# Padding of the expert row buffer in DRAM, and rescaling of the stored routing score, in a raw-Bass attention and mixture-of-experts layer

A Trainium2 kernel in raw Bass, reviewed for correctness before it was run.

## The reference

~~~python
import numpy as np
import jax
import jax.numpy as jnp
def _softmax(x, axis=-1):
    return jax.nn.softmax(x, axis=axis)
def _gelu(x):
    return jax.nn.gelu(x, approximate=True)
def _silu(x):
    return jax.nn.silu(x)
def _sigmoid(x):
    return jax.nn.sigmoid(x)
def _layernorm(x, axis=-1, eps=1e-05):
    m = jnp.mean(x, axis=axis, keepdims=True)
    v = jnp.var(x, axis=axis, keepdims=True)
    return (x - m) / jnp.sqrt(v + eps)
def _scatter_add(tgt, idx, src, axis=0):
    return tgt.at[idx].add(src)
def _segment_sum(src, seg, n):
    return jax.ops.segment_sum(src, seg, n)
kernel_name = 'mk_seq_preln_d1_jaxref_r8_f16ede'
def setup_inputs(seed: int=0):
    np.random.seed(seed)
    _w = jnp.asarray
    def _L0_attn_setup():
        import jax, jax.numpy as jnp
        import numpy as np
        D_MODEL = 256
        N_HEADS = 16
        HEAD_DIM = D_MODEL // N_HEADS
        SCALE = HEAD_DIM ** (-0.5)
        key = jax.random.key(seed)
        ks = jax.random.split(key, 9)
        B, L, D = (4, 512, D_MODEL)
        s = 1.0 / np.sqrt(D)
        inp = {'x': jax.random.normal(ks[0], (B, L, D), dtype=jnp.float32)}
        inp['Wq'] = jax.random.normal(ks[1], (D, D), dtype=jnp.float32) * s
        inp['bq'] = jnp.zeros((D,), dtype=jnp.float32)
        inp['Wk'] = jax.random.normal(ks[2], (D, D), dtype=jnp.float32) * s
        inp['bk'] = jnp.zeros((D,), dtype=jnp.float32)
        inp['Wv'] = jax.random.normal(ks[3], (D, D), dtype=jnp.float32) * s
        inp['bv'] = jnp.zeros((D,), dtype=jnp.float32)
        inp['Wo'] = jax.random.normal(ks[4], (D, D), dtype=jnp.float32) * s
        inp['bo'] = jnp.zeros((D,), dtype=jnp.float32)
        return inp
    _L0_attn_in = _L0_attn_setup()
    def _L0_ffn_setup():
        import jax, jax.numpy as jnp
        import numpy as np
        B, S, H = (4, 256, 256)
        INTER = 512
        E = 8
        TOPK = 2
        SHARED_I = INTER * 2
        def moe_forward(hidden_states, router_w, w1, w2, w_gate, w_up, w_down):
            b, s, h = hidden_states.shape
            x = hidden_states.reshape(-1, h)
            T = x.shape[0]
            logits = x @ router_w
            top_logits, top_indices = jax.lax.top_k(logits, TOPK)
            scores = jax.nn.softmax(top_logits, axis=-1)
            flat_idx = top_indices.reshape(-1)
            sorted_pos = jnp.argsort(flat_idx, stable=True)
            permuted = x[sorted_pos // TOPK]
            expert_ids = flat_idx[sorted_pos]
            out = jnp.zeros((T * TOPK, h), x.dtype)
            for e in range(E):
                mask = (expert_ids == e)[:, None]
                f1 = permuted * mask @ w1[e]
                g, u = jnp.split(f1, 2, axis=-1)
                act = jax.nn.silu(g) * u
                out = out + jnp.where(mask, act @ w2[e], 0.0)
            unperm = jnp.zeros_like(out).at[sorted_pos].set(out)
            combined = (unperm.reshape(T, TOPK, h) * scores[..., None]).sum(axis=1)
            shared = jax.nn.silu(x @ w_gate) * (x @ w_up) @ w_down
            return (combined + shared).reshape(b, s, h)
        key = jax.random.key(seed)
        ks = jax.random.split(key, 7)
        s = 0.02
        return {'hidden_states': jax.random.normal(ks[0], (B, S, H), jnp.float32), 'router_w': jax.random.normal(ks[1], (H, E), jnp.float32) * s, 'w1': jax.random.normal(ks[2], (E, H, 2 * INTER), jnp.float32) * s, 'w2': jax.random.normal(ks[3], (E, INTER, H), jnp.float32) * s, 'w_gate': jax.random.normal(ks[4], (H, SHARED_I), jnp.float32) * s, 'w_up': jax.random.normal(ks[5], (H, SHARED_I), jnp.float32) * s, 'w_down': jax.random.normal(ks[6], (SHARED_I, H), jnp.float32) * s}
    _L0_ffn_in = _L0_ffn_setup()
    _d = {'L0_attn_x': _L0_attn_in['x'], 'L0_attn_Wq': _L0_attn_in['Wq'], 'L0_attn_bq': _L0_attn_in['bq'], 'L0_attn_Wk': _L0_attn_in['Wk'], 'L0_attn_bk': _L0_attn_in['bk'], 'L0_attn_Wv': _L0_attn_in['Wv'], 'L0_attn_bv': _L0_attn_in['bv'], 'L0_attn_Wo': _L0_attn_in['Wo'], 'L0_attn_bo': _L0_attn_in['bo'], 'L0_ffn_router_w': _L0_ffn_in['router_w'], 'L0_ffn_w1': _L0_ffn_in['w1'], 'L0_ffn_w2': _L0_ffn_in['w2'], 'L0_ffn_w_gate': _L0_ffn_in['w_gate'], 'L0_ffn_w_up': _L0_ffn_in['w_up'], 'L0_ffn_w_down': _L0_ffn_in['w_down']}
    _x0 = _d['L0_attn_x']
    _d['L0_attn_x'] = jax.random.normal(jax.random.fold_in(jax.random.key(seed), 1), (8, 256, 256), dtype=_x0.dtype)
    del _x0
    return _d
def reference(L0_attn_x, L0_attn_Wq, L0_attn_bq, L0_attn_Wk, L0_attn_bk, L0_attn_Wv, L0_attn_bv, L0_attn_Wo, L0_attn_bo, L0_ffn_router_w, L0_ffn_w1, L0_ffn_w2, L0_ffn_w_gate, L0_ffn_w_up, L0_ffn_w_down):
    def _L0_attn_ref(x, Wq, bq, Wk, bk, Wv, bv, Wo, bo):
        import jax, jax.numpy as jnp
        import numpy as np
        D_MODEL = 256
        N_HEADS = 16
        HEAD_DIM = D_MODEL // N_HEADS
        SCALE = HEAD_DIM ** (-0.5)
        B, L, D = x.shape
        H, Hd = (N_HEADS, HEAD_DIM)
        q = jnp.einsum('bld,ed->ble', x, Wq) + bq
        k = jnp.einsum('bld,ed->ble', x, Wk) + bk
        v = jnp.einsum('bld,ed->ble', x, Wv) + bv
        phi_q = jax.nn.elu(q) + 1.0
        phi_k = jax.nn.elu(k) + 1.0
        phi_q = phi_q.reshape(B, L, H, Hd)
        phi_k = phi_k.reshape(B, L, H, Hd)
        v = v.reshape(B, L, H, Hd)
        kv_sum = jnp.cumsum(phi_k * v, axis=1)
        context = (phi_q * kv_sum).reshape(B, L, D) * SCALE
        return jnp.einsum('bld,ed->ble', context, Wo) + bo
    def _L0_ffn_ref(hidden_states, router_w, w1, w2, w_gate, w_up, w_down):
        import jax, jax.numpy as jnp
        import numpy as np
        B, S, H = (4, 256, 256)
        INTER = 512
        E = 8
        TOPK = 2
        SHARED_I = INTER * 2
        def moe_forward(hidden_states, router_w, w1, w2, w_gate, w_up, w_down):
            b, s, h = hidden_states.shape
            x = hidden_states.reshape(-1, h)
            T = x.shape[0]
            logits = x @ router_w
            top_logits, top_indices = jax.lax.top_k(logits, TOPK)
            scores = jax.nn.softmax(top_logits, axis=-1)
            flat_idx = top_indices.reshape(-1)
            sorted_pos = jnp.argsort(flat_idx, stable=True)
            permuted = x[sorted_pos // TOPK]
            expert_ids = flat_idx[sorted_pos]
            out = jnp.zeros((T * TOPK, h), x.dtype)
            for e in range(E):
                mask = (expert_ids == e)[:, None]
                f1 = permuted * mask @ w1[e]
                g, u = jnp.split(f1, 2, axis=-1)
                act = jax.nn.silu(g) * u
                out = out + jnp.where(mask, act @ w2[e], 0.0)
            unperm = jnp.zeros_like(out).at[sorted_pos].set(out)
            combined = (unperm.reshape(T, TOPK, h) * scores[..., None]).sum(axis=1)
            shared = jax.nn.silu(x @ w_gate) * (x @ w_up) @ w_down
            return (combined + shared).reshape(b, s, h)
        return moe_forward(hidden_states, router_w, w1, w2, w_gate, w_up, w_down)
    x = L0_attn_x
    x = x + _L0_attn_ref(_layernorm(x, axis=-1), L0_attn_Wq, L0_attn_bq, L0_attn_Wk, L0_attn_bk, L0_attn_Wv, L0_attn_bv, L0_attn_Wo, L0_attn_bo)
    x = x + _L0_ffn_ref(_layernorm(x, axis=-1), L0_ffn_router_w, L0_ffn_w1, L0_ffn_w2, L0_ffn_w_gate, L0_ffn_w_up, L0_ffn_w_down)
    return x
_drawn_inputs = setup_inputs
def setup_inputs(seed=0):
    import zlib
    import numpy as np
    out = dict(_drawn_inputs(seed))
    spreads = {'L0_attn_bq': (0.0, 0.1),
     'L0_attn_bk': (0.0, 0.1),
     'L0_attn_bv': (0.0, 0.1),
     'L0_attn_bo': (0.0, 0.721)}
    factors = {'L0_ffn_router_w': 8.0,
     'L0_ffn_w1': 8.0,
     'L0_ffn_w2': 8.0,
     'L0_ffn_w_gate': 8.0,
     'L0_ffn_w_up': 8.0,
     'L0_ffn_w_down': 8.0}
    for name, (base, spread) in spreads.items():
        noise = np.random.default_rng([zlib.crc32(name.encode()), seed]).standard_normal(out[name].shape)
        drawn = base * np.exp(spread * noise) if base else spread * noise
        out[name] = jnp.asarray(drawn.astype(out[name].dtype))
    for name, factor in factors.items():
        out[name] = (out[name] * factor).astype(out[name].dtype)
    return out
~~~

## The kernel before

This version produced NaN or inf:

~~~text
NonfiniteError: x_rows has 10240 nan elements, 15.625%
~~~

Parts that the change does not touch are left out, as marked.

~~~python
from contextlib import ExitStack
import concourse.bass as bass
from concourse import mybir
ALU = mybir.AluOpType
ACT = mybir.ActivationFunctionType
AX = mybir.AxisListType
F32 = mybir.dt.float32
F16 = mybir.dt.float16
I32 = mybir.dt.int32
U16 = mybir.dt.uint16
U32 = mybir.dt.uint32
P = 128
WS = 64.0
CS = 1.0 / 16.0
EPS = 1e-5
def layer_kernel(nc, x, w_att, w_bias, w_bo, w_shared, w_expert, out):
    B, L, D = x.shape
    NT = B * L // P
    TB = L // P
    KC = D // P
    HEAD_DIM = 16
    SCALE = float(HEAD_DIM) ** -0.5
    E = w_expert.shape[0]
    FS = w_shared.shape[2] // KC
    NP = FS // (2 * P)
    FE = w_expert.shape[2] // (2 * KC + D // P)
    FC = FE // P
    W1 = KC * 2 * FE
    NBLK = (2 * NT * P + E * (P - 1)) // P
    NBP = NBLK + 1
    BIG = 2 * NT * P
    CAP = NT * P + P
    RW = 2 * D + 16
    NX = 4
    NY = 4
    AW = w_att.shape[1]
    xrows = nc.dram_tensor("x_rows", (E * CAP + P, RW), U16, kind="Internal").ap()
# ... lines 38 to 40 left out
    with ExitStack() as ctx:
        def sb(name, shape, dt=F32):
            return ctx.enter_context(nc.sbuf_tensor(name, shape, dt))
        def bank(name):
            return ctx.enter_context(nc.psum_tensor(name, [P, 512], F32))
        def sem(name):
            return ctx.enter_context(nc.semaphore(name))
        wa_h, wa_l = sb("wa_h", [P, AW], F16), sb("wa_l", [P, AW], F16)
        ws_h, ws_l = sb("ws_h", [P, 3, KC * FS], F16), sb("ws_l", [P, 3, KC * FS], F16)
        EW = w_expert.shape[2]
# ... lines 51 to 63 left out
        minus_half = sb("minus_half", [P, TB])
        iota_i = sb("iota_i", [P, NBP], I32)
        iota_f = sb("iota_f", [P, NBP])
        base_i = sb("base_i", [P, E], I32)
        base0 = sb("base0", [P, E])
        row_i = sb("row_i", [P, 1], I32)
        row_f = sb("row_f", [P, 1])
        xs = sb("xs", [P, NT, D])
        bias = sb("bias", [P, 3, KC])
        bias1 = sb("bias1", [P, 2, KC])
# ... lines 74 to 87 left out
        xT1 = sb("xT1", [P, 2 * KC, L], F16)
        rows2 = [sb(f"rows2{n}", [P, TB, RW], F16) for n in range(2)]
        xT2 = [sb(f"xT2{n}", [P, 2 * KC, L], F16) for n in range(2)]
        row_tok = [r[:, :, 2 * D:2 * D + 2].bitcast(I32) for r in rows2]
        row_t = [r[:, :, 2 * D + 2:2 * D + 4].bitcast(F32) for r in rows2]
        row_e = [r[:, :, 2 * D + 4:2 * D + 6].bitcast(F32) for r in rows2]
        work = sb("work", [P, 5, KC, L])
        ek, rk, eq, rq, kvs = (work[:, n, :, :] for n in range(5))
        phik, kv, phiq, cx = ek, rk, eq, rq
        cx_h, cx_l = sb("cx_h", [P, KC, L], F16), sb("cx_l", [P, KC, L], F16)
        sg = [sb(f"sg{n}", [P, 512]) for n in range(2)]
        ab = [sb(f"ab{n}", [P, 512]) for n in range(2)]
        ah = [sb(f"ah{n}", [P, 512], F16) for n in range(NP)]
        al = [sb(f"al{n}", [P, 512], F16) for n in range(NP)]
        bT, bK, bV, bQ, bG, bU, bD, bR = (bank(n) for n in ("bT", "bK", "bV", "bQ", "bG", "bU", "bD", "bR"))
        LG = slice(0, TB * E)
        RK = slice(4 * E, 4 * E + TB * E)
        TT = slice(4 * E + TB * E, 4 * E + (TB + 1) * E)
        logit = sb("logit", [P, TB, E])
        top = sb("top", [P, TB, 8])
        topi = sb("topi", [P, TB, 8], U32)
        dlog = sb("dlog", [P, TB])
        eif = sb("eif", [P, TB, 2])
        oh = sb("oh", [P, TB, 2, E])
        member = sb("member", [P, TB, E], F16)
        bases = [sb(f"base{n}", [P, E]) for n in (1, 2)]
        rank = sb("rank", [P, TB, E])
        pick = sb("pick", [P, TB, 2, E])
        slot = sb("slot", [P, TB, 2])
        slot_u = [sb(f"slot_u{n}", [P, TB, 2], U32) for n in range(2)]
        count, nblk, bend = sb("count", [P, E]), sb("nblk", [P, E]), sb("bend", [P, E])
        cnt_i, blk_i = sb("cnt_i", [P, E], I32), sb("blk_i", [P, E], I32)
        hop, gap = sb("hop", [P, E]), sb("gap", [P, E])
        plan = work[:, 0:2, :, :].rearrange("p a k l -> p (a k l)")
        bcmp, bmul = (plan[:, n * NBP * E:(n + 1) * NBP * E].rearrange("p (b e) -> p b e", e=E) for n in range(2))
        by_blk = [plan[:, n * NBP:(n + 1) * NBP] for n in range(2 * E, 2 * E + 9)]
        bexp, bexp_c, boff, boff_c, last, past, pad_f, sign, score = by_blk
        blk_expert, blk_row = sb("blk_expert", [P, NBP], I32), sb("blk_row", [P, NBP], I32)
        pad_i = sb("pad_i", [P, NBP], I32)
        meta = sb("meta", [P, NBP, 8], U16)
        meta_tok = meta[:, :, 0:2].bitcast(I32)
        meta_t = meta[:, :, 2:4].bitcast(F32)
        meta_e = meta[:, :, 4:6].bitcast(F32)
        dst_row = sb("dst_row", [P, NBP], I32)
        xg = [work[:, 2 + n // 2, n % 2, :].bitcast(F16).rearrange("p (c l) -> p c l", l=P) for n in range(NX)]
        ya = [xn[1 - n // 2][:, n % 2, :] for n in range(NY)]
        names = """x0_in x1_in x_in att_k_in att_k_hi att_k_lo att_in bias_in up_in gate_in down_in ex_in att_hi att_lo sh_hi sh_scaled sh_lo sh_pool_lo ex_hi ex_lo
            const_pool const_dve bias_done out_saved
            ln0 pln ln2_step mv1_done ve2 pow0 pow2 norm1_done norm2_done xn1 xn2 xbo
            t1 h1_done l1_done xT1_in h2_done l2_done xT2_in
            k_ps v_ps q_ps ek_done rk_done eq_done rq_done
            phik_done kv_done kvs_done phiq_done cx_done cxh_done cxl_done wo_ps x1_done
            g_ps u_ps sg_done a_done ah_done al_done d_ps x2_done
            r_ps logit_done top_done topi_done dlog_done eif_done oh_done member_done rank_ps rank_done pick_done slot_done slotu_done base_done
            tok_done t_done e_done rows_clear saved0 saved1
            rt bexp_done pad_done
            xg_in0 xg_in1 xg_in2 xg_in3 sign_done score_done dst_done ta_ps o_ps y_done scattered""".split()
        S = {n: sem(n) for n in names}
        block = ctx.enter_context(nc.Block())
        def product(pe, dst, lhs_h, lhs_l, rhs_h, rhs_l, n, first=True, last=True, lone=False):
            steps = [(lhs_h, rhs_h), (lhs_h, rhs_l), (lhs_l, rhs_h)]
            for s, (a, b) in enumerate(steps):
                for c in range(n):
                    ins = pe.matmul(dst, a(c), b(c), start=first and s == 0 and c == 0,
                                    stop=last and s == 2 and c == n - 1, skip_group_check=lone)
            return ins
        def expert_part(e, j, lo):
            if j < 2:
                half = slice(j * W1 // 2, (j + 1) * W1 // 2)
                return we[:, lo, e, half], stage[:, half]
            return wd[:, e, :, lo, :], stage[:, W1:EW].rearrange("p (c n) -> p c n", n=D)
        SHARED = [(1, 1), (0, 0), (0, 1), (1, 0), (2, 0)]
# ... lines 160 to 168 left out
        def _(sp):
# ... lines 170 to 175 left out
            for m, part_in in ((1, "up_in"), (0, "gate_in"), (2, "down_in")):
                sp.dma_start(stage_sh[:, m * KC * FS:(m + 1) * KC * FS], w_shared[:, m, :]).then_inc(S[part_in], 16)
            sp.dma_start(xs[:, 2 * TB:NT, :].rearrange("p (b t) d -> p b t d", t=TB),
                         x[2:B].rearrange("b (t p) d -> p b t d", p=P)).then_inc(S["x_in"], 16)
            sp.dma_start(stage[:], w_expert[0]).then_inc(S["ex_in"], 16)
# ... lines 181 to 194 left out
            def load_weights(e):
                sp.wait_ge(S["ex_hi"], 3 * e)
                sp.wait_ge(S["ex_lo"], 3 * e)
                sp.dma_start(stage[:], w_expert[e]).then_inc(S["ex_in"], 16)
            def save(i):
                sp.wait_ge(S["x2_done"], i + 1)
                sp.dma_start(outv[i], xs_of(i)).then_inc(S["out_saved"], 16)
            for i in range(B):
                if i >= 2:
                    save(i - 2)
                if i < B - 1:
                    turn1(i + 1)
                turn2(i)
                if i >= 1:
                    load_weights(i)
            row_reg = sp.alloc_register("row_reg")
            def load_rows(b):
                if b >= NX:
                    sp.wait_ge(S["u_ps"], NP * B + b - NX + 1)
                sp.reg_load(row_reg, blk_row[0:1, b:b + 1])
                at = sp.snap(row_reg, min_val=0, max_val=E * CAP)
                src = xrows[bass.ds(at, P), :]
                sp.dma_start_transpose(xg[b % NX], src[:, 0:2 * D].bitcast(F16)).then_inc(S[f"xg_in{b % NX}"], 16)
                sp.dma_start(meta[:, b, :], src[:, 2 * D:2 * D + 8]).then_inc(S[f"xg_in{b % NX}"], 16)
            save(B - 2)
            sp.wait_ge(S["bexp_done"], 1)
            for i in (B - 2, B - 1):
                saved, n = saved_before(i + 2)
                sp.wait_ge(saved, n)
            for b in range(NX):
                load_rows(b)
            save(B - 1)
            for b in range(NX, NBLK):
                load_rows(b)
            sp.wait_ge(S["out_saved"], 16 * B)
            sp.wait_ge(S["scattered"], 16 * NBLK)
        @block.gpsimd
        def _(pool):
            pool.memset(ident[:], 0.0).then_inc(S["const_pool"], 1)
            pool.memset(ones16[:], 1.0).then_inc(S["const_pool"], 1)
            pool.memset(minus_half[:], -0.5).then_inc(S["const_pool"], 1)
            pool.wait_ge(S["const_pool"], 3)
            pool.affine_select(out=ident[:], in_=ident[:], compare_op=ALU.not_equal, fill=1.0, base=0,
                               pattern=[[-1, P]], channel_multiplier=1).then_inc(S["const_pool"], 1)
            pool.affine_select(out=tri[:], in_=ones16[:], compare_op=ALU.is_ge, fill=0.0, base=-1,
                               pattern=[[1, P]], channel_multiplier=-1).then_inc(S["const_pool"], 1)
            pool.iota(iota_i[:], pattern=[[1, NBP]], base=0, channel_multiplier=0).then_inc(S["const_pool"], 1)
            pool.iota(base_i[:], pattern=[[CAP, E]], base=0, channel_multiplier=0).then_inc(S["const_pool"], 1)
            pool.iota(row_i[:], pattern=[[0, 1]], base=0, channel_multiplier=1).then_inc(S["const_pool"], 1)
            pool.wait_ge(S["ln0"], 5)
            pool.tensor_tensor(y0[0][:], ve[0][:], minus_half[:], ALU.pow).then_inc(S["pow0"], 1)
            PLN = 7
            def norm1(i):
                at = PLN * (i - 1)
                pool.wait_ge(S["mv1_done"], TB * i)
                if i >= 2:
                    pool.wait_ge(S["xn1"], TB * i)
                pool.tensor_scalar(ve[0][:], mv[0][:, :, 1], EPS, None, ALU.add).then_inc(S["pln"], 1)
                pool.wait_ge(S["pln"], at + 1)
                pool.tensor_tensor(y0[0][:], ve[0][:], minus_half[:], ALU.pow).then_inc(S["pln"], 1)
                pool.wait_ge(S["pln"], at + 2)
                pool.tensor_tensor(nt_[0][:], y0[0][:], y0[0][:], ALU.mult).then_inc(S["pln"], 1)
                pool.wait_ge(S["pln"], at + 3)
                pool.tensor_tensor(nu[0][:], nt_[0][:], ve[0][:], ALU.mult).then_inc(S["pln"], 1)
                pool.wait_ge(S["pln"], at + 4)
                pool.tensor_scalar(nw[:], nu[0][:], 0.5, -1.5, ALU.mult, ALU.add).then_inc(S["pln"], 1)
                pool.wait_ge(S["pln"], at + 5)
                pool.tensor_tensor(neg[:], nw[:], y0[0][:], ALU.mult).then_inc(S["pln"], 1)
                pool.wait_ge(S["pln"], at + 6)
                pool.tensor_tensor(shift[0][:], mv[0][:, :, 0], neg[:], ALU.mult).then_inc(S["pln"], 1)
                pool.tensor_scalar(rstd[0][:], neg[:], -1.0, None, ALU.mult).then_inc(S["norm1_done"], 1)
# ... lines 266 to 268 left out
            def add_bo(i):
                pool.wait_ge(S["xn1"], TB * (i + 1))
                pool.tensor_tensor(xs_of(i), xs_of(i), bo[:].rearrange("p (o d) -> p o d", o=1).to_broadcast((P, TB, D)),
                                   ALU.add).then_inc(S["xbo"], 1)
            def shared_lo(n, m, h):
                (hi, src), (lo, _) = shared_part(m, h, ws_h), shared_part(m, h, ws_l)
                pool.wait_ge(S["sh_scaled"], n)
                pool.tensor_tensor(lo, src, hi, ALU.subtract).then_inc(S["sh_pool_lo"], 1)
            def token_ids(i):
                if i >= 2:
                    pool.wait_ge(*saved_before(i))
                pool.iota(row_tok[i % 2], pattern=[[P, TB], [1, 1]], base=i * L, channel_multiplier=1).then_inc(S["tok_done"], 1)
            def to_rows(i):
                q = i % 2
                pool.wait_ge(S["l2_done"], i + 1)
                pool.wait_ge(S["tok_done"], i + 1)
                pool.wait_ge(S["t_done"], i + 1)
                pool.wait_ge(S["e_done"], i + 1)
                pool.wait_ge(S["slotu_done"], i + 1)
                pool.nop(nofuse=True)
                for t in range(TB):
                    for k in range(2):
                        pool.indirect_dma_start(xrows, bass.IndirectOffsetOnAxis(ap=slot_u[q][:, t, k:k + 1], axis=0),
                                                rows2[q][:, t, :].bitcast(U16), None).then_inc(S[f"saved{q}"], 16)
            for q in range(2):
                pool.memset(rows2[q][:, :, 2 * D:RW], 0.0).then_inc(S["rows_clear"], 1)
            pool.wait_ge(S["rows_clear"], 2)
            token_ids(0)
            token_ids(1)
            pool.wait_ge(S["bias_in"], 32)
            add_bo(0)
            norm1(1)
            shared_lo(1, 1, 1)
            add_bo(1)
            pow2(0)
            shared_lo(2, 2, 0)
            for i in range(1, B):
                if i < B - 1:
                    norm1(i + 1)
                    add_bo(i + 1)
                if i >= 2:
                    token_ids(i)
# ... lines 311 to 313 left out
            def scatter(b):
# ... lines 315 to 318 left out
                pool.nop(nofuse=True)
                pool.indirect_dma_start(out_rows, bass.IndirectOffsetOnAxis(ap=dst_row[:, b:b + 1], axis=0),
                                        ya[b % NY], None, bounds_check=NT * P - 1, oob_is_err=False,
                                        compute_op=ALU.add).then_inc(S["scattered"], 16)
            pool.wait_ge(S["out_saved"], 16 * B)
            for b in range(NBLK):
                scatter(b)
        @block.tensor
        def _(pe):
# ... lines 328 to 467 left out
            def expert(b):
                return pe.snap(expert_reg[b % 2], min_val=0, max_val=E - 1)
            pe.wait_ge(S["bexp_done"], 1)
            load_expert(0)
            down(B - 1, 3)
# ... lines 473 to 485 left out
        def _(act):
            def exps(i):
                for src, ready, e, r, m, ed, rd, used in ((bK, "k_ps", ek, rk, 1, "ek_done", "rk_done", "kvs_done"),
# ... lines 489 to 492 left out
                    for c in range(KC):
                        act.activation(e[:, c, :], src[:, c * L:(c + 1) * L], ACT.Exp, bias=bias[:, m, c:c + 1],
                                       scale=1.0 / WS).then_inc(S[ed], 1)
                    for c in range(KC):
                        act.activation(r[:, c, :], src[:, c * L:(c + 1) * L], ACT.Identity, bias=bias1[:, m, c:c + 1],
                                       scale=1.0 / WS).then_inc(S[rd], 1)
            def context_hi(i):
                act.wait_ge(S["cx_done"], i + 1)
                if i >= 1:
                    act.wait_ge(S["wo_ps"], i)
                act.activation(cx_h[:], cx, ACT.Copy).then_inc(S["cxh_done"], 1)
            def normed1(i):
                act.wait_ge(S["norm1_done"], i)
# ... lines 506 to 509 left out
                for t in range(TB):
                    act.activation(xn[0][:, t, :], xs[:, TB * i + t, :], ACT.Identity, bias=shift[0][:, t:t + 1],
                                   scale=rstd[0][:, t:t + 1]).then_inc(S["xn1"], 1)
                act.wait_ge(S["xn1"], TB * (i + 1))
                if i >= 2:
                    act.wait_ge(S["xT1_in"], 16 * TB * (i - 1))
                act.activation(rows1[:, :, 0, :], xn[0][:], ACT.Copy).then_inc(S["h1_done"], 1)
            def normed2(i):
                act.wait_ge(S["norm2_done"], 2 * (i + 1))
                if i >= 1:
                    act.wait_ge(S["l2_done"], i)
                for t in range(TB):
                    act.activation(xn[1][:, t, :], xs[:, TB * i + t, :], ACT.Identity, bias=shift[1][:, t:t + 1],
                                   scale=rstd[1][:, t:t + 1]).then_inc(S["xn2"], 1)
                act.wait_ge(S["xn2"], TB * (i + 1))
                if i >= 2:
                    act.wait_ge(*saved_before(i))
                    act.wait_ge(S["xT2_in"], 16 * TB * (i - 1))
                act.activation(rows2[i % 2][:, :, 0:D], xn[1][:], ACT.Copy).then_inc(S["h2_done"], 1)
            def silu(n, q):
                act.wait_ge(S["g_ps"], n + 1)
                if n >= 2:
                    act.wait_ge(S["a_done"], n - 1)
                act.activation(sg[q][:], bG[:], ACT.Silu, scale=1.0 / WS).then_inc(S["sg_done"], 1)
            def act_hi(i, f):
                n = NP * i + f
                act.wait_ge(S["a_done"], n + 1)
                if i >= 1:
                    act.wait_ge(S["d_ps"], n - NP + 1)
                act.activation(ah[f][:], ab[f % 2][:], ACT.Copy).then_inc(S["ah_done"], 1)
            def choice(i):
                act.wait_ge(S["dlog_done"], i + 1)
                if i >= 2:
                    act.wait_ge(*saved_before(i))
                else:
                    act.wait_ge(S["rows_clear"], 2)
                act.activation(row_t[i % 2].rearrange("p t o -> p (t o)"), dlog[:], ACT.Tanh, scale=0.5).then_inc(S["t_done"], 1)
                act.wait_ge(S["eif_done"], i + 1)
                act.activation(row_e[i % 2], eif[:, :, 0:1], ACT.Copy).then_inc(S["e_done"], 1)
            def expert_hi(e, j):
                if j == 0:
                    act.wait_ge(S["ex_in"], 16 * (e + 1))
                dst, src = expert_part(e, j, 0)
                act.activation(dst, src, ACT.Copy, scale=WS).then_inc(S["ex_hi"], 1)
            def shared_hi(m, h):
                dst, src = shared_part(m, h, ws_h)
                act.activation(dst, src, ACT.Copy, scale=WS).then_inc(S["sh_hi"], 1)
            def shared_scale(m, h):
                _, src = shared_part(m, h, ws_h)
                act.wait_ge(S["sh_hi"], SHARED.index((m, h)) + 1)
                act.activation(src, src, ACT.Copy, scale=WS).then_inc(S["sh_scaled"], 1)
            act.wait_ge(S["att_k_in"], 16)
            act.activation(wa_h[:, 0:KC * D], stage_att[:, 0:KC * D], ACT.Copy, scale=WS).then_inc(S["att_k_hi"], 1)
            act.wait_ge(S["t1"], 1)
            act.activation(xT1[:, 0:KC, :].rearrange("p k l -> p (k l)"), bT[:], ACT.Copy).then_inc(S["h1_done"], 1)
            act.wait_ge(S["att_in"], 16)
            act.activation(wa_h[:, KC * D:AW], stage_att[:, KC * D:AW], ACT.Copy, scale=WS).then_inc(S["att_hi"], 1)
            act.wait_ge(S["bias_done"], 2)
            exps(0)
# ... lines 569 to 613 left out
            def routed_act_hi(b):
# ... lines 615 to 617 left out
                else:
                    act.wait_ge(S["o_ps"], b - 1)
                act.activation(ah[b % 2][:], bK[:], ACT.Copy).then_inc(S["ah_done"], 1)
            def result(b):
                act.wait_ge(S["o_ps"], b + 1)
# ... lines 623 to 636 left out
        def _(dve):
            def stats(n, i, s, at):
                for t in range(TB):
                    dve.bn_stats(st[n][:, t, :], xs[:, TB * i + t, :]).then_inc(S[s], 1)
                dve.wait_ge(S[s], at + 2)
                dve.nop(nofuse=True)
            def stats1(i):
# ... lines 644 to 648 left out
            LN = 6
            def stats2(i):
                at = LN * i
                stats(1, i, "ln2_step", at)
                for t in range(TB):
                    dve.bn_aggr(mv[1][:, t, :], st[1][:, t, :]).then_inc(S["ln2_step"], 1)
                dve.wait_ge(S["ln2_step"], at + 4)
                dve.tensor_scalar(ve[1][:], mv[1][:, :, 1], EPS, None, ALU.add).then_inc(S["ve2"], 1)
            def newton2(i, k):
                s = S["ln2_step"]
# ... lines 659 to 682 left out
            def keys(i):
# ... lines 684 to 689 left out
                for c in range(KC):
                    dve.scalar_tensor_tensor(out=kv[:, c, :], in0=bV[:, c * L:(c + 1) * L], scalar=bias_v[:, c:c + 1],
                                             in1=phik[:, c, :], op0=ALU.add, op1=ALU.mult).then_inc(S["kv_done"], 1)
            def sums(i):
                dve.wait_ge(S["kv_done"], KC * (i + 1))
                dve.tensor_tensor_scan(kvs.rearrange("p k l -> p (k l)"), keep[:].rearrange("p k l -> p (k l)"),
                                       kv.rearrange("p k l -> p (k l)"), 0.0, ALU.mult, ALU.add
                                       ).then_inc(S["kvs_done"], 1)
            def queries(i):
# ... lines 699 to 702 left out
            def context(i):
                dve.wait_ge(S["phiq_done"], i + 1)
                dve.wait_ge(S["kvs_done"], i + 1)
                dve.scalar_tensor_tensor(out=cx, in0=kvs, scalar=SCALE * CS / WS, in1=phiq, op0=ALU.mult,
                                         op1=ALU.mult).then_inc(S["cx_done"], 1)
            def context_lo(i):
                dve.wait_ge(S["cxh_done"], i + 1)
                dve.tensor_tensor(cx_l[:], cx, cx_h[:], ALU.subtract).then_inc(S["cxl_done"], 1)
            def residual(i):
                dve.wait_ge(S["wo_ps"], i + 1)
                dve.wait_ge(S["xbo"], i + 1)
                dve.scalar_tensor_tensor(out=xs_of(i), in0=bT[:].rearrange("p (t d) -> p t d", t=TB), scalar=1.0 / (WS * CS),
                                         in1=xs_of(i), op0=ALU.mult, op1=ALU.add).then_inc(S["x1_done"], 1)
                dve.wait_ge(S["x1_done"], i + 1)
                dve.nop(nofuse=True)
            def swiglu(n, q):
                dve.wait_ge(S["sg_done"], n + 1)
                dve.wait_ge(S["u_ps"], n + 1)
                dve.scalar_tensor_tensor(out=ab[q][:], in0=bU[:], scalar=1.0 / WS, in1=sg[q][:], op0=ALU.mult,
                                         op1=ALU.mult).then_inc(S["a_done"], 1)
            def act_lo(i, f):
                dve.wait_ge(S["ah_done"], NP * i + f + 1)
                dve.tensor_tensor(al[f][:], ab[f % 2][:], ah[f][:], ALU.subtract).then_inc(S["al_done"], 1)
            def shared_out(i):
                dve.wait_ge(S["d_ps"], NP * (i + 1))
                dve.scalar_tensor_tensor(out=xs_of(i), in0=bD[:].rearrange("p (t d) -> p t d", t=TB), scalar=1.0 / WS,
                                         in1=xs_of(i), op0=ALU.mult, op1=ALU.add).then_inc(S["x2_done"], 1)
            def logits(i, k):
                if k == 0:
                    dve.wait_ge(S["r_ps"], i + 1)
                    dve.tensor_scalar(logit[:], bR[:, LG].rearrange("p (t e) -> p t e", e=E), 1.0 / WS, None,
                                      ALU.mult).then_inc(S["logit_done"], 1)
                elif k == 1:
                    dve.wait_ge(S["logit_done"], i + 1)
                    dve.nop(nofuse=True)
                    for t in range(TB):
                        dve.max(top[:, t, :], logit[:, t, :]).then_inc(S["top_done"], 1)
                elif k == 2:
                    dve.wait_ge(S["top_done"], TB * (i + 1))
                    dve.nop(nofuse=True)
                    for t in range(TB):
                        dve.max_index(topi[:, t, :], top[:, t, :], logit[:, t, :]).then_inc(S["topi_done"], 1)
                    if i >= 1:
                        dve.wait_ge(S["t_done"], i)
                    dve.tensor_tensor(dlog[:], top[:, :, 0], top[:, :, 1], ALU.subtract).then_inc(S["dlog_done"], 1)
                elif k == 3:
                    dve.wait_ge(S["topi_done"], TB * (i + 1))
                    if i >= 1:
                        dve.wait_ge(S["e_done"], i)
                    dve.tensor_copy(eif[:], topi[:, :, 0:2]).then_inc(S["eif_done"], 1)
                elif k == 4:
                    dve.wait_ge(S["eif_done"], i + 1)
                    dve.tensor_tensor(oh[:].rearrange("p t k e -> p (t k) e"),
                                      iota_f[:, 0:E].rearrange("p (o e) -> p o e", o=1).to_broadcast((P, 2 * TB, E)),
                                      eif[:].rearrange("p t (k o) -> p (t k) o", o=1).to_broadcast((P, 2 * TB, E)),
                                      ALU.is_equal).then_inc(S["oh_done"], 1)
                else:
                    dve.wait_ge(S["oh_done"], i + 1)
                    dve.tensor_tensor(member[:], oh[:, :, 0, :], oh[:, :, 1, :], ALU.add).then_inc(S["member_done"], 1)
            def slots(i, k):
                if k == 0:
# ... lines 764 to 767 left out
                    dve.tensor_tensor(rank[:], bR[:, RK].rearrange("p (t e) -> p t e", e=E),
                                      now[:].rearrange("p (o e) -> p o e", o=1).to_broadcast((P, TB, E)), ALU.add
                                      ).then_inc(S["rank_done"], 1)
                    dve.tensor_tensor(bases[i % 2][:], now[:], bR[:, TT], ALU.add).then_inc(S["base_done"], 1)
                elif k == 1:
                    dve.wait_ge(S["rank_done"], i + 1)
                    dve.tensor_tensor(pick[:], oh[:], rank[:].rearrange("p t (o e) -> p t o e", o=1).to_broadcast((P, TB, 2, E)),
                                      ALU.mult).then_inc(S["pick_done"], 1)
                elif k == 2:
                    dve.wait_ge(S["pick_done"], i + 1)
                    dve.tensor_reduce(slot[:], pick[:], AX.X, ALU.add).then_inc(S["slot_done"], 1)
                else:
                    dve.wait_ge(S["slot_done"], i + 1)
# ... lines 781 to 783 left out
            def expert_lo(e, j):
                dve.wait_ge(S["ex_hi"], 3 * e + j + 1)
                (hi, src), (lo, _) = expert_part(e, j, 0), expert_part(e, j, 1)
                dve.scalar_tensor_tensor(out=lo, in0=src, scalar=WS, in1=hi, op0=ALU.mult, op1=ALU.subtract
                                         ).then_inc(S["ex_lo"], 1)
            def shared_lo(m, h):
                dve.wait_ge(S["sh_hi"], SHARED.index((m, h)) + 1)
                (hi, src), (lo, _) = shared_part(m, h, ws_h), shared_part(m, h, ws_l)
                dve.scalar_tensor_tensor(out=lo, in0=src, scalar=WS, in1=hi, op0=ALU.mult, op1=ALU.subtract
                                         ).then_inc(S["sh_lo"], 1)
            dve.wait_ge(S["x0_in"], 16)
# ... lines 795 to 797 left out
            dve.wait_ge(S["ln0"], 4)
            dve.tensor_scalar(ve[0][:], mv[0][:, :, 1], EPS, None, ALU.add).then_inc(S["ln0"], 1)
            dve.memset(keep[:], 1.0).then_inc(S["const_dve"], 1)
            dve.wait_ge(S["const_dve"], 1)
# ... lines 802 to 807 left out
            dve.wait_ge(S["ln0"], 7)
            dve.scalar_tensor_tensor(out=rstd[0][:], in0=nu[0][:], scalar=1.5, in1=y0[0][:], op0=ALU.add,
                                     op1=ALU.mult).then_inc(S["ln0"], 1)
            dve.wait_ge(S["ln0"], 8)
# ... lines 812 to 825 left out
            dve.wait_ge(S["bias_in"], 32)
            dve.tensor_scalar(bias1[:], bias[:, 0:2, :], 1.0, None, ALU.add).then_inc(S["bias_done"], 1)
            dve.tensor_scalar(bias_v[:], bias[:, 2, :], WS, None, ALU.mult).then_inc(S["bias_done"], 1)
            dve.wait_ge(S["const_pool"], 8)
            dve.tensor_copy(iota_f[:], iota_i[:]).then_inc(S["const_dve"], 1)
# ... lines 831 to 897 left out
            act_lo(B - 1, 0)
            swiglu(n + 1, 1)
            for k in range(4):
                slots(B - 1, k)
            act_lo(B - 1, 1)
            n_rt = [0]
            def then(ins, wait=True):
                n_rt[0] += 1
                ins.then_inc(S["rt"], 1)
                if wait:
                    dve.wait_ge(S["rt"], n_rt[0])
            over = lambda a, m: a.rearrange("p (o m) -> p o m", o=1).to_broadcast((P, m, a.shape[1]))
            wide = lambda a, m: a.rearrange("p (m o) -> p m o", o=1).to_broadcast((P, a.shape[1], m))
            base = bases[(B - 1) % 2]
            dve.wait_ge(S["base_done"], B)
            then(dve.tensor_tensor(count[:], base[:], base0[:], ALU.subtract))
            then(dve.tensor_scalar(cnt_i[:], count[:], float(P - 1), None, ALU.add), wait=False)
            then(dve.tensor_tensor(hop[:, 0:E - 1], base[:, 1:E], base[:, 0:E - 1], ALU.subtract))
            then(dve.tensor_scalar(blk_i[:], cnt_i[:], 7, None, ALU.arith_shift_right))
            then(dve.tensor_copy(nblk[:], blk_i[:]))
            then(dve.tensor_tensor_scan(bend[:], ones16[:, 0:E], nblk[:], 0.0, ALU.mult, ALU.add), wait=False)
            then(dve.tensor_scalar(gap[:], nblk[:], -float(P), float(CAP), ALU.mult, ALU.add))
            then(dve.tensor_tensor(bcmp, wide(iota_f[:], E), over(bend[:], NBP), ALU.is_ge))
            then(dve.tensor_tensor(bmul, bcmp, over(gap[:], NBP), ALU.mult), wait=False)
            then(dve.tensor_reduce(bexp, bcmp, AX.X, ALU.add))
            then(dve.tensor_reduce(boff, bmul, AX.X, ALU.add), wait=False)
            then(dve.tensor_scalar(bexp_c, bexp, float(E - 1), None, ALU.min))
            dve.tensor_copy(blk_expert[:], bexp_c).then_inc(S["rt"], 1)
            n_rt[0] += 1
            then(dve.scalar_tensor_tensor(out=boff_c, in0=iota_f[:], scalar=float(P), in1=boff, op0=ALU.mult, op1=ALU.add))
            then(dve.tensor_scalar(boff, boff_c, float(E * CAP), None, ALU.min))
            dve.tensor_copy(blk_row[:], boff).then_inc(S["bexp_done"], 1)
            swiglu(n + 2, 0)
            act_lo(B - 1, 2)
            then(dve.tensor_tensor(bmul[:, :, 0:E - 1], bcmp[:, :, 0:E - 1], over(hop[:, 0:E - 1], NBP), ALU.mult))
            then(dve.tensor_reduce(last, bmul[:, :, 0:E - 1], AX.X, ALU.add), wait=False)
            then(dve.tensor_scalar(past, boff, row_f[:, 0:1], base[:, 0:1], ALU.add, ALU.subtract))
            then(dve.tensor_tensor(pad_f, past, last, ALU.is_ge))
            then(dve.tensor_scalar(past, pad_f, float(BIG), None, ALU.mult))
            dve.tensor_copy(pad_i[:], past).then_inc(S["pad_done"], 1)
            expert_lo(E - 1, 0)
            swiglu(n + 3, 1)
            expert_lo(E - 1, 1)
            act_lo(B - 1, 3)
            expert_lo(E - 1, 2)
            def routed_act_lo(b):
                dve.wait_ge(S["ah_done"], NP * B + b + 1)
                dve.tensor_tensor(al[b % 2][:], bK[:], ah[b % 2][:], ALU.subtract).then_inc(S["al_done"], 1)
            def placed(b, k):
                if k == 0:
                    dve.wait_ge(S[f"xg_in{b % NX}"], 32 * (b // NX + 1))
                    dve.tensor_scalar(sign[:, b:b + 1], meta_e[:, b, :], bexp_c[:, b:b + 1], -0.5, ALU.is_equal, ALU.add
                                      ).then_inc(S["sign_done"], 1)
                    dve.scalar_tensor_tensor(out=dst_row[:, b:b + 1], in0=meta_tok[:, b, :], scalar=2 * BIG - 1,
                                             in1=pad_i[:, b:b + 1], op0=ALU.bitwise_and, op1=ALU.bitwise_or
                                             ).then_inc(S["dst_done"], 1)
                else:
                    dve.wait_ge(S["sign_done"], b + 1)
                    dve.tensor_scalar(score[:, b:b + 1], meta_t[:, b, :], sign[:, b:b + 1], 0.5, ALU.mult, ALU.add
                                      ).then_inc(S["score_done"], 1)
            dve.wait_ge(S["pad_done"], 1)
            shared_out(B - 1)
            for b in range(NBLK):
                placed(b, 0)
                if b >= 1:
                    routed_act_lo(b - 1)
                placed(b, 1)
                swiglu(NP * B + b, b % 2)
            routed_act_lo(NBLK - 1)
def kernel(**inputs):
    import numpy as np
    import concourse.bacc as bacc
    from concourse.bass_utils import run_bass_kernel_spmd
    a = {k: np.asarray(v) for k, v in inputs.items()}
# ... lines 972 to 985 left out
    args = [nc.dram_tensor(k, v.shape, mybir.dt.from_np(v.dtype), kind="ExternalInput").ap() for k, v in arrays.items()]
    out = nc.dram_tensor("out_y", a["L0_attn_x"].shape, F32, kind="ExternalOutput").ap()
# ... lines 988 to 991 left out
~~~

## The change

Blocks of 128 rows are read from `x_rows`, and the last block of each expert runs past the rows that were scattered there. The change makes the sync engine write 128 zero rows behind each expert's last row, using end positions that the vector engine computes, and a zero block at `E * CAP` for blocks past the end. It also stores tanh of half the logit gap divided by `WS`, so that the per-row score carries the 1/64 that undoes the scaling of the expert weights.

~~~diff
--- before.py
+++ after.py
@@ -105,9 +105,9 @@
         TT = slice(4 * E + TB * E, 4 * E + (TB + 1) * E)
         logit = sb("logit", [P, TB, E])
         top = sb("top", [P, TB, 8])
         topi = sb("topi", [P, TB, 8], U32)
-        dlog = sb("dlog", [P, TB])
+        dlog, half_gap = sb("dlog", [P, TB]), sb("half_gap", [P, TB])
         eif = sb("eif", [P, TB, 2])
         oh = sb("oh", [P, TB, 2, E])
         member = sb("member", [P, TB, E], F16)
         bases = [sb(f"base{n}", [P, E]) for n in (1, 2)]
@@ -128,8 +128,10 @@
         meta_tok = meta[:, :, 0:2].bitcast(I32)
         meta_t = meta[:, :, 2:4].bitcast(F32)
         meta_e = meta[:, :, 4:6].bitcast(F32)
         dst_row = sb("dst_row", [P, NBP], I32)
+        end_i = sb("end_i", [P, E], I32)
+        zero_row = sb("zero_row", [P, RW], U16)
         xg = [work[:, 2 + n // 2, n % 2, :].bitcast(F16).rearrange("p (c l) -> p c l", l=P) for n in range(NX)]
         ya = [xn[1 - n // 2][:, n % 2, :] for n in range(NY)]
         names = """x0_in x1_in x_in att_k_in att_k_hi att_k_lo att_in bias_in up_in gate_in down_in ex_in att_hi att_lo sh_hi sh_scaled sh_lo sh_pool_lo ex_hi ex_lo
             const_pool const_dve bias_done out_saved
@@ -138,10 +140,10 @@
             k_ps v_ps q_ps ek_done rk_done eq_done rq_done
             phik_done kv_done kvs_done phiq_done cx_done cxh_done cxl_done wo_ps x1_done
             g_ps u_ps sg_done a_done ah_done al_done d_ps x2_done
             r_ps logit_done top_done topi_done dlog_done eif_done oh_done member_done rank_ps rank_done pick_done slot_done slotu_done base_done
-            tok_done t_done e_done rows_clear saved0 saved1
-            rt bexp_done pad_done
+            tok_done tanh_done t_done e_done rows_clear saved0 saved1
+            rt end_done padded bexp_done pad_done
             xg_in0 xg_in1 xg_in2 xg_in3 sign_done score_done dst_done ta_ps o_ps y_done scattered""".split()
         S = {n: sem(n) for n in names}
         block = ctx.enter_context(nc.Block())
         def product(pe, dst, lhs_h, lhs_l, rhs_h, rhs_l, n, first=True, last=True, lone=False):
@@ -206,8 +208,16 @@
                     turn1(i + 1)
                 turn2(i)
                 if i >= 1:
                     load_weights(i)
+            end_reg = sp.alloc_register("end_reg")
+            sp.wait_ge(S["rows_clear"], 3)
+            sp.dma_start(xrows[E * CAP:E * CAP + P, :], zero_row[:]).then_inc(S["padded"], 16)
+            sp.wait_ge(S["end_done"], 1)
+            for e in range(E):
+                sp.reg_load(end_reg, end_i[0:1, e:e + 1])
+                at = sp.snap(end_reg, min_val=e * CAP, max_val=e * CAP + NT * P)
+                sp.dma_start(xrows[bass.ds(at, P), :], zero_row[:]).then_inc(S["padded"], 16)
             row_reg = sp.alloc_register("row_reg")
             def load_rows(b):
                 if b >= NX:
                     sp.wait_ge(S["u_ps"], NP * B + b - NX + 1)
@@ -220,8 +230,9 @@
             sp.wait_ge(S["bexp_done"], 1)
             for i in (B - 2, B - 1):
                 saved, n = saved_before(i + 2)
                 sp.wait_ge(saved, n)
+            sp.wait_ge(S["padded"], 16 * (E + 1))
             for b in range(NX):
                 load_rows(b)
             save(B - 1)
             for b in range(NX, NBLK):
@@ -291,9 +302,10 @@
                         pool.indirect_dma_start(xrows, bass.IndirectOffsetOnAxis(ap=slot_u[q][:, t, k:k + 1], axis=0),
                                                 rows2[q][:, t, :].bitcast(U16), None).then_inc(S[f"saved{q}"], 16)
             for q in range(2):
                 pool.memset(rows2[q][:, :, 2 * D:RW], 0.0).then_inc(S["rows_clear"], 1)
-            pool.wait_ge(S["rows_clear"], 2)
+            pool.memset(zero_row[:], 0).then_inc(S["rows_clear"], 1)
+            pool.wait_ge(S["rows_clear"], 3)
             token_ids(0)
             token_ids(1)
             pool.wait_ge(S["bias_in"], 32)
             add_bo(0)
@@ -538,15 +550,19 @@
                     act.wait_ge(S["d_ps"], n - NP + 1)
                 act.activation(ah[f][:], ab[f % 2][:], ACT.Copy).then_inc(S["ah_done"], 1)
             def choice(i):
                 act.wait_ge(S["dlog_done"], i + 1)
+                if i >= 1:
+                    act.wait_ge(S["t_done"], i)
+                act.activation(half_gap[:], dlog[:], ACT.Tanh, scale=0.5).then_inc(S["tanh_done"], 1)
+                act.wait_ge(S["eif_done"], i + 1)
                 if i >= 2:
                     act.wait_ge(*saved_before(i))
                 else:
-                    act.wait_ge(S["rows_clear"], 2)
-                act.activation(row_t[i % 2].rearrange("p t o -> p (t o)"), dlog[:], ACT.Tanh, scale=0.5).then_inc(S["t_done"], 1)
-                act.wait_ge(S["eif_done"], i + 1)
+                    act.wait_ge(S["rows_clear"], 3)
                 act.activation(row_e[i % 2], eif[:, :, 0:1], ACT.Copy).then_inc(S["e_done"], 1)
+                act.wait_ge(S["tanh_done"], i + 1)
+                act.activation(row_t[i % 2].rearrange("p t o -> p (t o)"), half_gap[:], ACT.Copy, scale=1.0 / WS).then_inc(S["t_done"], 1)
             def expert_hi(e, j):
                 if j == 0:
                     act.wait_ge(S["ex_in"], 16 * (e + 1))
                 dst, src = expert_part(e, j, 0)
@@ -742,9 +758,9 @@
                     dve.nop(nofuse=True)
                     for t in range(TB):
                         dve.max_index(topi[:, t, :], top[:, t, :], logit[:, t, :]).then_inc(S["topi_done"], 1)
                     if i >= 1:
-                        dve.wait_ge(S["t_done"], i)
+                        dve.wait_ge(S["tanh_done"], i)
                     dve.tensor_tensor(dlog[:], top[:, :, 0], top[:, :, 1], ALU.subtract).then_inc(S["dlog_done"], 1)
                 elif k == 3:
                     dve.wait_ge(S["topi_done"], TB * (i + 1))
                     if i >= 1:
@@ -909,8 +925,9 @@
             over = lambda a, m: a.rearrange("p (o m) -> p o m", o=1).to_broadcast((P, m, a.shape[1]))
             wide = lambda a, m: a.rearrange("p (m o) -> p m o", o=1).to_broadcast((P, a.shape[1], m))
             base = bases[(B - 1) % 2]
             dve.wait_ge(S["base_done"], B)
+            dve.tensor_copy(end_i[:], base[:]).then_inc(S["end_done"], 1)
             then(dve.tensor_tensor(count[:], base[:], base0[:], ALU.subtract))
             then(dve.tensor_scalar(cnt_i[:], count[:], float(P - 1), None, ALU.add), wait=False)
             then(dve.tensor_tensor(hop[:, 0:E - 1], base[:, 1:E], base[:, 0:E - 1], ALU.subtract))
             then(dve.tensor_scalar(blk_i[:], cnt_i[:], 7, None, ALU.arith_shift_right))
@@ -952,9 +969,9 @@
                                              in1=pad_i[:, b:b + 1], op0=ALU.bitwise_and, op1=ALU.bitwise_or
                                              ).then_inc(S["dst_done"], 1)
                 else:
                     dve.wait_ge(S["sign_done"], b + 1)
-                    dve.tensor_scalar(score[:, b:b + 1], meta_t[:, b, :], sign[:, b:b + 1], 0.5, ALU.mult, ALU.add
+                    dve.tensor_scalar(score[:, b:b + 1], meta_t[:, b, :], sign[:, b:b + 1], 0.5 / WS, ALU.mult, ALU.add
                                       ).then_inc(S["score_done"], 1)
             dve.wait_ge(S["pad_done"], 1)
             shared_out(B - 1)
             for b in range(NBLK):
~~~

## The check

The check is the build for the chip, then a run in the instruction-level simulator with its race detector on. The run must end, and the outputs must be finite and agree with the reference within bounds. The ways it can end:

A. it passes
B. a data race: two accesses to the same memory (SBUF, PSUM or DRAM) that nothing orders, a PSUM bank conflict among them
C. a semaphore race: a wait that different increments can meet, or an increment or clear that is not ordered with a wait and can change what the wait sees
D. deadlock or hang: instructions wait on each other for ever, whether the build finds the cycle, the simulator stops, or the run times out
E. NaN or inf turns up in an output or on the way
F. wrong values: finite, but they differ from the reference by more than the check allows
G. a read of memory that was never written or still holds another tile's data, or an access out of bounds
H. the build refuses the kernel: no space, an operand or instruction that the hardware rules do not allow, or a check of the builder such as low-precision accumulation
I. the chip stops the program with an error

## The review, before the run

**Coverage of the padding.** The old failure fits unwritten rows. 10240 NaN at 15.625% is 20 rows of 512 in one 128×512 block.
- After the last turn, `base[e]` is `e*CAP + count_e`, and `rank` is an exclusive prefix (`tri` has base -1). The last written row is therefore `base[e]-1`.
- The zero DMA covers `base[e] .. base[e]+127`, which holds the tail of any partial block.
- With `CAP = 2176` and `count_e <= 2048`, the last zero row is at most `(e+1)*CAP - 1`. No other expert's region is touched.
- Blocks past the end clamp to `E*CAP`, which the static DMA zeroes. The tensor has `E*CAP + P` rows, so both DMAs stay in bounds.
- `snap` bounds of `e*CAP` to `e*CAP + NT*P` match the possible values. All values are below 2^24, so the copy to `end_i` is exact.

**Order of pad writes against other accesses to `x_rows`.**
- Reads come after `sp.wait_ge(S["padded"], 16 * (E + 1))`. Nine DMAs give 144 and the wait is 144, so only the full sum meets it.
- Pad writes and Pool's indirect saves of the last two turns are not ordered with each other. They touch disjoint rows, so this is safe if the race detector uses real addresses.
- A detector that took the whole `xrows` pattern for an indirect DMA would object here. The saves are also unordered among themselves, and the previous version ran past them. This place deserves the least trust.

**`end_i`.** It is written once, after `dve.wait_ge(S["base_done"], B)`. SP reads it after `end_done >= 1`. Nothing reuses it.

**`zero_row`.** Pool's memset is the third `rows_clear` increment. SP, Pool and ACT all wait for 3, and there are exactly three increments. It is never rewritten.

**Deadlock.** SP now stops at `end_done` before `save(B - 2)`. In the code shown, DVE reaches `end_done` without anything SP issues later. `load_weights(7)` is already issued inside the loop. `out_saved` is waited on only by Pool before scattering and by SP at the end, as far as shown. No cycle is visible.

**`choice`, trip by trip.**
- `half_gap` is rewritten only after `t_done >= i`, when its copy of trip i-1 has finished.
- `dlog` is rewritten only after `tanh_done >= i`, which is its only reader.
- `eif` is still guarded by `e_done`.
- `row_e` and `row_t` are both written after `saved_before(i)`, or after `rows_clear` 3 for the first two trips.
- `to_rows` waits for both `e_done` and `t_done`, so their swapped order is harmless.
- The same-engine read of `half_gap` has `act.wait_ge(S["tanh_done"], i + 1)`.

**Numerics.**
- `sign` is ±0.5, so the score is `(0.5 ± 0.5*tanh(d/2))/64`, a sigmoid over `WS`.
- `swiglu` already divides u by `WS`, and the second expert product carries `WS` again. The 1/64 therefore belongs in the score, provided that the omitted part of `result` uses only `score` as its scale.
- Padding rows give zero activations. Their `dst_row` is `0 | 4096`, above the bound 2047, so the scatter drops them.

**Aliased buffers.** `plan` uses `work` slots 0–1 and `xg` uses slots 2–3. Their last attention readers finish before `bexp_done`. `xg_in*` counts of 32 per round are gated by `u_ps`, and `meta` has its own column per block.

**DMA streams.** The new copies are plain DMAs. All visible transposes stay on SP, so there is no second transpose stream.

**Space and limits.** `zero_row` adds 1056 bytes per partition, and `end_i` and `half_gap` about 40. The Trainium skill's SBUF page leaves about 208 KiB usable. The heavy aliasing suggests little slack, and the declarations left out prevent an exact sum. There are about 106 semaphores.

**Residual risk.** The earlier run stopped while loading rows, so the routed tail may not have been exercised to the end. That covers the transposed activations, `scalar_tensor_tensor` with bitwise operations, and the accumulating scatter. The visible parts are consistent: 39 blocks is the exact upper bound, and `ah_done`, `al_done` and `a_done` continue their counts.

Chances: A 66%, B 10%, C 2%, D 4%, E 3%, F 8%, G 2%, H 4%, I 1%.

Forecast: A

## The result

The version passed the check. It also gave the right result on a Trainium2 chip.

## Why

**The tail rows are now written.** The earlier run reported 10240 NaN elements, 15.625%. That is 10240 of 65536, or 20 rows of a 128 by 512 read, and it matches the read of `src[:, 0:2 * D]`. Twenty unwritten rows means a partly filled block, not a block past the end, which would have had all 128 rows unwritten.

With `TB = 2`, `NT = 16`, `CAP = 2176` and `E = 8`, `base[e]` after the last turn is the row behind expert e's last row. The copies to `xrows[bass.ds(at, P), :]` start there and write 128 rows, while a tail needs at most 127. The end position is at most `e*CAP + 2048`, so the last zero row is at most `(e+1)*CAP - 1`, inside that expert's region.

`zero_row` is `RW` wide. It therefore covers both the 512 transposed columns and the 8 columns read into `meta`. A row of only `2 * D` columns would have left the columns read into `meta` unwritten in the padding rows (not run).

**Blocks past the end.** `boff` is clamped by `float(E * CAP)`, and the static copy zeroes `xrows[E * CAP:E * CAP + P, :]`. Without that copy, any such block would read unwritten rows (not run).

**Order against the readers.** Nine copies each add 16 to `padded`, and SP waits at `sp.wait_ge(S["padded"], 16 * (E + 1))`, which is 144. Only the complete sum meets it. A wait of 128 could be met while some copy still had bytes to land. The Trainium skill's page "DMA: Bandwidth & Descriptors" says that an intermediate count does not tell which bytes have landed. The existing waits on `saved` still cover the scattered rows.

**Order against the scatters into `x_rows`.** Nothing orders the zero copies against Pool's indirect saves of the last two turns. They are safe because expert e's saves go to rows below `base[e]`, and the zeros start at `base[e]` and stay below `(e+1)*CAP`. Zeroing from the start position instead could have overwritten real rows (not run). The pass shows that the detector did not object.

**`end_i` and `zero_row`.** DVE writes `end_i` once, after `dve.wait_ge(S["base_done"], B)`, and SP loads it after `end_done`. `zero_row` is written once, its memset is the third `rows_clear` increment, and the visible waits were raised from 2 to 3.

**Progress.** In SP's code the wait on `end_done` stands after the loop holding the last `load_weights` and before `save(B - 2)`. In DVE's code the holder, `dve.tensor_copy(end_i[:], base[:])`, stands after the wait on `base_done`. The visible code up to there needs nothing that SP issues later, and the run ended.

**The score.** `row_t` holds tanh/64, `sign` is plus or minus 0.5, and the added constant is `0.5 / WS`. The score is therefore the two-way softmax weight divided by 64, which cancels the `WS` on the second expert product. Scaling only one of the two terms would have spoiled the weight (not run). `half_gap` is rewritten only after `act.wait_ge(S["t_done"], i)`, and `dlog` only after `dve.wait_ge(S["tanh_done"], i)`. Each semaphore counts one per trip.

**Not settled.** No run isolates the padding from the rescaling. The earlier version stopped at the NaN, so its routed values were not compared with the reference. That the omitted part of `result` applies no second division follows only from the pass and the matching algebra. Whether any block past the end occurred in the checked inputs is not shown.

## On a chip

A simulator pass leaves open the real landing order of DMA writes; the Trainium skill's page "DMA: Bandwidth & Descriptors" is the ground for this. Here the version also gave the right result on a Trainium2 chip, which answers this for the run made, but nothing shown says how close the margins were.

## The review in hindsight

The forecast was right. The step that decided it was working out `base[e]` as the end of each expert's rows and checking both edges: the tail of at most 127 rows is covered, and row `(e+1)*CAP - 1` is the limit. The clamp at `E*CAP` and the sum of 144 closed the rest of the change, and the algebra of the score closed the second half.

The review rightly put its least trust in the unordered writes to `x_rows`. It argued from disjoint rows, and the pass bears that out.

There are small flaws. The count "about 106 semaphores" should be 104. The sentence "Their last attention readers finish before `bexp_done`" is stated without a line to support it, although the aliasing was not part of the change. The review read the 20 NaN rows correctly but did not draw the further conclusion that they point to a partial tail and say nothing about the clamped blocks.

## What to carry to other kernels

When a kernel reads fixed-size blocks from a buffer filled by scatter, compute the exact end of each filled range and check that the padding covers the last block, every column that any reader takes, and the blocks past the end. Check also that the padding stays inside its own region, since disjoint rows may be all that keeps it apart from the scatters. Where several DMAs that nothing orders among themselves share one semaphore, wait for their complete sum before relying on any of them. When a scale factor moves into a stored value, follow it through every term of the formula that uses it.
